# A change to a kernel

A Trainium2 kernel in raw Bass. Each change is traced through the code before it is run; then its result is given, and at the end why.

## The inputs

From the reference program:

~~~python
kernel_name = 'mk_early_fusion_d1_tok_img768_r4_755968'
~~~

The reference program's inputs, by name, type and shape:

~~~text
x: float32 [32, 64, 64, 3]
txt: float32 [32, 32, 192]
L0_tok_W: float32 [768, 192]
L0_tok_b: float32 [192]
L0_tok_pos_emb: float32 [16, 192]
L0_attn_Wq: float32 [192, 192]
L0_attn_bq: float32 [192]
L0_attn_Wk: float32 [192, 192]
L0_attn_bk: float32 [192]
L0_attn_Wv: float32 [192, 192]
L0_attn_bv: float32 [192]
L0_attn_Wo: float32 [192, 192]
L0_attn_bo: float32 [192]
L0_ffn_gate_w: float32 [8, 192]
L0_ffn_w13: float32 [8, 1024, 192]
L0_ffn_w2: float32 [8, 192, 512]
L0_ffn_norm_w: float32 [8, 192]
~~~

## The kernel

This version passes the check below. Parts that the changes do not touch are left out, as marked.

~~~python
from contextlib import ExitStack
import numpy as np
import concourse.bass as bass
from concourse import mybir
F32 = mybir.dt.float32
F32R = mybir.dt.float32r
BF16 = mybir.dt.bfloat16
U32 = mybir.dt.uint32
ALU = mybir.AluOpType
ACT = mybir.ActivationFunctionType
AX = mybir.AxisListType
P = 128
B, IMG, PATCH, CH = 32, 64, 16, 3
NPATCH = (IMG // PATCH) ** 2
PDIM = PATCH * PATCH * CH
PK = PDIM // P
NTXT = 32
S = NPATCH + NTXT
D = 192
D0, D1 = P, D - P
HEADS, HD = 12, 16
N = B * S
HALF = 64
GROUPS = 4
GT = 3
GP = 4
NT = GROUPS * GT
NPAIR = GROUPS * GP
GTOK = GT * P
E, H = 8, 512
MH = H // P
CAP = -(-5 * 2 * N // (4 * E))
CC, CR = 4, CAP // 4
ROW = D + E + 3
W_COL, ID_COL, RSTD_COL, RMS_COL = D, D + E, D + E + 1, D + E + 2
SPP = E * CAP // P
FAR = 1.0e5
LN_EPS, RMS_EPS = 1e-5, 1e-6
# ... lines 39 to 46 stand in the diff
SMALL = SPARE0 + SPP
# ... lines 48 to 57 left out
        at = (np.arange(P) + i * P) % S
# ... lines 59 to 62 left out
    for lo in (0, HALF):
# ... lines 64 to 81 left out
def projected(j):
    i, g = j % GP, j // GP
    t = {2: GT * g, 3: GT * g + 1, 0: GT * g - 1}.get(i)
    return t if t is not None and 0 <= t < NT else None
def last_tile(j):
# ... lines 87 to 93 stand in the diff
        def sb(name, shape, dt=F32):
            return ctx.enter_context(nc.sbuf_tensor(name, shape, dt))
        def sem(name):
            return ctx.enter_context(nc.semaphore(name))
        idle_sb = sb("idle_sb", [P, 512], BF16)
        ident_sb = sb("ident_sb", [P, P])
        rope_sb = sb("rope_sb", [P, GT, 2, D])
        mask_sb = sb("mask_sb", [P, S])
        maskb_sb = sb("maskb_sb", [P, S], BF16)
        identb_sb = sb("identb_sb", [P, P], BF16)
        small_sb = sb("small_sb", [P, SMALL])
        orderf_sb = sb("orderf_sb", [P, P])
        before_sb = sb("before_sb", [P, P], BF16)
        every_sb = sb("every_sb", [P, P], BF16)
# ... lines 108 to 115 stand in the diff
        wv0_sb = sb("wv0_sb", [P, D])
        wv1_sb = sb("wv1_sb", [D1 + 1, D])
        wo0_sb = sb("wo0_sb", [P, D + E])
        wo1_sb = sb("wo1_sb", [D1 + 1, D + E])
        wot0_sb = sb("wot0_sb", [P, D + 1])
        wot1_sb = sb("wot1_sb", [D1, D + 1])
        gate_sb = sb("gate_sb", [P, 2, E])
        gatec_sb = sb("gatec_sb", [P, 2, E])
        early = sb("early", [P, PK * B * NPATCH])
        patch_sb = early[:, :].rearrange("p (k n) -> p k n", k=PK)
        rawa_sb = early[:, 0:2 * H]
        rawb_sb = early[:, 2 * H:4 * H]
        blank = sb("blank", [P, SPP * ROW])
        zero_sb = blank[:, :].rearrange("p (a r) -> p a r", r=ROW)
# ... lines 130 to 137 left out
        zs = keys[0:CR, 0:E * CC * ROW].rearrange("p (e c r) -> p e c r", e=E, c=CC)
        h_all = sb("h_all", [P, NT, D])
# ... lines 140 to 155 left out
        pr = sb("pr", [P, 2, HEADS, HALF])
        pT = sb("pT", [P, 2, HEADS // 2, P])
        rden = sb("rden", [P, HEADS])
        att = sb("att", [P, D])
# ... lines 160 to 168 stand in the diff
        top = sb("top", [P, NT, E])
        choice = sb("choice", [P, NT, E], U32)
        chosen = sb("chosen", [P, GT, 2])
        hot = sb("hot", [P, GT, 2, E])
        hots = sb("hots", [P, GT, E], BF16)
        count = sb("count", [P, E])
        pos = sb("pos", [P, GT, E])
        posk = sb("posk", [P, GT, 2, E])
        pk = sb("pk", [P, GT * 2])
        base = sb("base", [P, GT * 2])
        over = sb("over", [P, GT * 2])
        gapd = sb("gapd", [P, GT])
        ratio = sb("ratio", [P, GT])
        total = sb("total", [P, GT])
        wts = sb("wts", [P, GT, 2])
        wk = sb("wk", [P, GT, 2, E])
        slot = sb("slot", [P, NT * 2], U32)
        wah = sb("wah", [P, 2, 2 * H], F32R)
        wal = sb("wal", [P, 2, 2 * H], F32R)
        wbh = sb("wbh", [P, 2, 2 * H], F32R)
        wbl = sb("wbl", [P, 2, 2 * H], F32R)
# ... lines 190 to 196 left out
        sc = [ctx.enter_context(nc.psum_tensor(f"scores{i}", [P, 2, 512], F32)) for i in range(2)]
        b4 = ctx.enter_context(nc.psum_tensor("bank4", [P, 512], F32))
        b5 = ctx.enter_context(nc.psum_tensor("bank5", [P, 512], F32))
        b6 = ctx.enter_context(nc.psum_tensor("bank6", [P, 512], F32))
        b7 = ctx.enter_context(nc.psum_tensor("bank7", [P, 512], F32))
# ... lines 202 to 208 stand in the diff
        s_rope = [sem(f"rope_phase{i}_in") for i in range(GT)]
        s_mask = sem("mask_in"); s_order = sem("order_in")
        s_wv = [sem("wv0_in"), sem("wv1_in")]
        s_wo = [sem("wo0_in"), sem("wo1_in")]
        s_wot = [sem("wot0_in"), sem("wot1_in")]
        s_gatew = [sem("gate0_in"), sem("gate1_in")]
        s_ptok_in = sem("patch_tokens_placed")
# ... lines 216 to 224 stand in the diff
        s_xn = sem("xn_ready"); s_xt = sem("xn_turned"); s_xT = sem("xT_ready")
        s_qkp = sem("qk_product"); s_std = sem("std1_ready"); s_rot = sem("rope_parts")
# ... lines 227 to 229 left out
        s_sc = sem("scores"); s_mx = sem("maximum_ready"); s_sh = sem("scores_shifted"); s_exp = sem("exp_ready")
# ... lines 231 to 237 stand in the diff
        s_gap = sem("logit_gap"); s_ratio = sem("ratio_ready"); s_slot = sem("slot_ready")
        s_disp = sem("slots_written")
        s_raw = [sem("w13_in_even"), sem("w13_in_odd")]; s_w2 = [sem("w2_in_even"), sem("w2_in_odd")]
        s_nw = [sem(f"norm_w{i}_in") for i in range(3)]
        s_zs = [sem(f"rows_of_expert{e}_in") for e in range(E)]
        s_zn = sem("z_scaled"); s_zt = sem("z_turned"); s_zh = sem("z_high"); s_z = sem("z_ready")
        s_wh = sem("weights_high"); s_wl = sem("weights_rest")
        s_up = sem("up_product"); s_silu = sem("silu_ready"); s_hT = sem("hidden_ready")
        s_down = sem("down_product"); s_xw = sem("x_weighted"); s_yw = sem("y_weighted")
        s_tok = sem("token_index"); s_add = sem("added")
        block = ctx.enter_context(nc.Block())
# ... lines 249 to 261 stand in the diff
            sp.dma_start(wot0_sb[:, :], wot[0:P, :]).then_inc(s_wot[0], 16)
            sp.dma_start(wot1_sb[:, :], wot[P:D, :]).then_inc(s_wot[1], 16)
            sp.dma_start(wo0_sb[:, 0:D], wo[0:P, :]).then_inc(s_wo[0], 16)
# ... lines 265 to 278 left out
            def load_w13(e):
                at = s_raw[e % 2]
                sp.dma_start(rawa_sb, w13[e * D:e * D + P, :]).then_inc(at, 16)
                for lo in (0, D1):
                    sp.dma_start(rawb_sb[lo:lo + D1, :], w13[e * D + P:(e + 1) * D, :]).then_inc(at, 16)
            def load_w2(e):
                sp.dma_start(w2_sb[:, e % 2, :, :],
                             w2[e * H:(e + 1) * H, :].rearrange("(m p) d -> p m d", p=P)).then_inc(s_w2[e % 2], 16)
            load_w13(0)
            load_w2(0)
# ... lines 289 to 320 stand in the diff
                pe.transpose(bank[0:D1, P:2 * P], xn[:, D0:D], ident_sb[:, :]).then_inc(s_xt, 1)
# ... lines 322 to 398 left out
            def project(t):
                pe.wait_ge(s_oT, pairs_for(t))
                g, lo = (t // GT) % 2, (t % GT) * P
                pe.matmul(b6[:, 0:D + E], oT0[:, g, lo:lo + P], wo0_sb[:, :], start=True, stop=False)
# ... lines 403 to 408 stand in the diff
                        pe.matmul(bank[:, i * E:(i + 1) * E], every_sb[:, :], hots[:, q, :], start=(q == 0), stop=False)
                    pe.matmul(bank[:, i * E:(i + 1) * E], before_sb[:, :], hots[:, i, :], start=(i == 0), stop=True)
                for q in range(n):
# ... lines 412 to 430 stand in the diff
            pe.wait_ge(s_patch_rest, 16)
# ... lines 432 to 464 stand in the diff
                    v_product(j)
# ... lines 466 to 477 left out
                if i == 1:
                    v_product(j)
# ... lines 480 to 496 stand in the diff
                    pe.wait_ge(s_z, 2 * e)
                for n, bank in enumerate((b4, b5)):
                    for c in range(CC):
                        mm = pe.transpose(bank[:, c * CR:(c + 1) * CR], zn[:, c, n * P:(n + 1) * P],
                                          ident_sb[0:CR, 0:CR])
                    mm.then_inc(s_zt, 1)
            def expert(e):
# ... lines 504 to 543 left out
                else:
# ... lines 545 to 550 left out
                    pe.wait_ge(s_hT, MH * (e + 1))
                    for c in range(2):
# ... lines 553 to 575 stand in the diff
                act.copy(xT0[:, g, lo:lo + P], bank[:, 0:P])
                act.copy(xT1[0:D1, g, lo:lo + P], bank[0:D1, P:2 * P]).then_inc(s_xT, 1)
# ... lines 578 to 616 left out
            def weight(b):
# ... lines 618 to 625 stand in the diff
            for j in range(NPAIR + 1):
# ... lines 627 to 632 stand in the diff
                        act.wait_ge(s_wog, 1)
                        act.copy((wo0_sb, wo1_sb)[n][:, D:D + E], b6[0:w, n * E:(n + 1) * E]).then_inc(s_wogc, 1)
# ... lines 635 to 644 left out
                if i in (1, 2) and j < NPAIR:
# ... lines 646 to 659 stand in the diff
                if e >= 2:
                    act.wait_ge(s_up, MH * (e - 1))
# ... lines 662 to 674 stand in the diff
                    act.wait_ge(s_yw, CC * e)
                for c in range(CC):
                    ins = act.mul(xw[:, c, :], zs[:, e, c, 0:D], zs[:, e, c, W_COL + e:W_COL + e + 1])
# ... lines 678 to 685 stand in the diff
                    act.wait_ge(s_up, MH * e + m + 1)
                    if e >= 1 or m >= 2:
                        act.wait_ge(s_hT, MH * e + m - 1)
# ... lines 689 to 696 left out
        def _(dve):
# ... lines 698 to 702 left out
            dve.memset(vbd[:, :, :, :, :, :], 0.0).then_inc(s_pre, 1)
# ... lines 704 to 722 stand in the diff
                for t in tiles:
                    ins = dve.bn_stats(stats[:, t - lo, :], h_all[:, t, :])
                stat[0] += 1
                ins.then_inc(s_stat, 1)
                dve.wait_ge(s_stat, stat[0])
                for t in tiles:
                    ins = dve.bn_aggr(mv[:, t, :], stats[:, t - lo, :])
                stat[0] += 1
                ins.then_inc(s_stat, 1)
                dve.wait_ge(s_stat, stat[0])
                dve.tensor_scalar(ve1[:, lo:hi], mv[:, lo:hi, 1], LN_EPS, None, ALU.add).then_inc(s_var1, 1)
            def deviation(tiles, n):
                lo, hi = tiles[0], tiles[-1] + 1
                dve.wait_ge(s_rstd1, n + 1)
                dve.tensor_tensor(std1[:, lo:hi], ve1[:, lo:hi], rstd1[:, lo:hi], ALU.mult).then_inc(s_std, 1)
            def norm1(t):
                if t >= 1:
                    dve.wait_ge(s_xt, t)
                dve.tensor_scalar(xn[:, :], h_all[:, t, :], mv[:, t:t + 1, 0], rstd1[:, t:t + 1],
                                  ALU.subtract, ALU.mult).then_inc(s_xn, 1)
            def rotate(t):
# ... lines 744 to 759 left out
                for k in range(2):
                    ins = dve.tensor_tensor(rs4[:, :, :, k], pairs[:, :, :, 1 - k],
# ... lines 762 to 786 left out
            def link(ins):
# ... lines 788 to 815 stand in the diff
                    dve.wait_ge(s_slot, b)
                dve.wait_ge(s_choice, hi)
                link(dve.tensor_copy(chosen[:, 0:n, :], choice[:, lo:hi, 0:2]))
                ex = small_sb[:, EXP0:EXP0 + E].unsqueeze(1).to_broadcast([P, 2 * n, E])
                link(dve.tensor_tensor(hot[:, 0:n, :, :].rearrange("p a b e -> p (a b) e"), ex,
# ... lines 821 to 851 stand in the diff
                dve.tensor_tensor(h_all[:, t, :], sc[t // 2][:, t % 2, 0:D], h_all[:, t, :], ALU.add).then_inc(s_hin, 1)
                dve.wait_ge(s_hin, t + 1)
                statistics((t,), t)
# ... lines 855 to 881 stand in the diff
                if j < NPAIR:
                    shift(j)
                t = projected(j - 1)
                if t is not None:
# ... lines 886 to 918 stand in the diff
                    dve.wait_ge(s_zt, 2 * e)
                dve.tensor_copy(tok[:, e, :], zs[:, e, :, ID_COL]).then_inc(s_tok, 1)
                rms = zs[:, e, :, RMS_COL:RMS_COL + 1]
# ... lines 922 to 934 stand in the diff
                dve.scalar_tensor_tensor(z0l[:, par, :], b4[:, 0:CAP], nw0_sb[:, e:e + 1],
                                         z0h[:, par, :].bitcast(F32), ALU.mult, ALU.subtract).then_inc(s_z, 1)
                dve.wait_ge(s_zh, 2 * e + 2)
                low = z1[D1:P, par, :]
                dve.scalar_tensor_tensor(low, b5[D1:P, 0:CAP], nw1_sb[D1:P, e:e + 1],
                                         low.bitcast(F32), ALU.mult, ALU.subtract).then_inc(s_z, 1)
# ... lines 941 to 948 stand in the diff
                more = e + 1 < E
# ... lines 950 to 973 left out
        def _(pool):
            pool.memset(keys[:, 0:4 * 4 * GTOK], 0.0).then_inc(s_kzero, 1)
            def rstd(tiles, n):
                lo, hi = tiles[0], tiles[-1] + 1
                pool.wait_ge(s_var1, n + 1)
                pool.tensor_tensor(rstd1[:, lo:hi], ve1[:, lo:hi], small_sb[:, POW0:POW0 + hi - lo],
                                   ALU.pow).then_inc(s_rstd1, 1)
            def rotated(t):
                pool.wait_ge(s_rot, t + 1)
                if t >= 1:
                    pool.wait_ge(s_kt, t)
                pool.tensor_tensor(kk[:, 0:D], rc[:, D:2 * D], rs[:, D:2 * D], ALU.add)
                pool.tensor_tensor(kk[:, D:2 * P], rc[:, D + D0:2 * D], rs[:, D + D0:2 * D], ALU.add).then_inc(s_k, 1)
                if t >= 1:
                    pool.wait_ge(s_qt, t)
                def four(x):
                    return x[:, 0:P].rearrange("p (j par d) -> p par j d", par=2, d=HD)
                def two(x):
                    return x[:, P:D].rearrange("p (j par d) -> p par j d", par=2, d=HD)
                pool.tensor_tensor(qp[:, 0:288].rearrange("p (par x) -> p par x", x=144)[:, :, 0:P].rearrange(
                    "p par (j x) -> p par j x", x=32)[:, :, :, 0:HD], four(rc), four(rs), ALU.add)
                pool.tensor_tensor(qp[:, 256:416].rearrange("p (par x) -> p par x", x=80)[:, :, 0:64].rearrange(
# ... lines 996 to 1020 stand in the diff
            pool.wait_ge(s_ids, 1)
# ... lines 1022 to 1032 stand in the diff
                    pool.wait_ge(s_disp, 16)
# ... lines 1034 to 1036 left out
            for e in range(E):
# ... lines 1038 to 1040 left out
                for c in range(CC):
                    pool.wait_ge(s_yw, CC * e + c + 1)
                    pool.indirect_dma_start(
                        out=out, out_offset=bass.IndirectOffsetOnAxis(ap=tok[:, e, c:c + 1], axis=0),
# ... lines 1045 to 1051 stand in the diff
           L0_ffn_norm_w):
    import concourse.bacc as bacc
    from concourse.bass_utils import run_bass_kernel_spmd
    g = IMG // PATCH
# ... lines 1056 to 1067 stand in the diff
            np.concatenate([a["L0_attn_bq"], a["L0_attn_bk"], np.zeros(E, np.float32)])[None, :]], axis=0),
# ... lines 1069 to 1087 left out
~~~

## The check

Each version is built for the chip and then run in the instruction-level simulator with its race detector on. The run must end, and the outputs must be finite and agree with the reference within bounds. A version can fail by a data race, a semaphore race, a deadlock, NaN or inf, wrong values, a read of memory that it has not written, or a refusal by the build. The simulator fills memory that was never written with NaN and refuses most reads of bytes that still belong to an earlier tile.

## Change 1, to the kernel above

~~~diff
--- before.py
+++ after.py
@@ -39,8 +39,8 @@
 assert CAP == 480 and N == 1536 and GTOK == 2 * S * GP
 ORDER = [0, 2, 4, 6, 1, 3, 5, 7, 8, 10, 9, 11]
 VCOLS = np.concatenate([np.arange(h * HD, (h + 1) * HD) for h in ORDER])
-SCATTERED = {5: (0,), 6: (1,), 7: (2,), 9: (3,), 10: (4,), 11: (5,), 13: (6, 7), 14: (8,), 16: (9, 10, 11)}
-BATCHES = [(0, 1, 2), (3, 4, 5), (6, 7, 8), (9, 10), (11,)]
+SCATTERED = {5: (0,), 6: (1,), 7: (2,), 9: (3,), 10: (4,), 11: (5,), 13: (6, 7), 14: (8,), 15: (9,), 16: (11,)}
+BATCHES = [(0, 1, 2), (3, 4, 5), (6, 7, 8), (9,), (10,), (11,)]
 EXP0, POW0 = 0, E
 IDS0 = POW0 + 3
 SPARE0 = IDS0 + NT
@@ -87,7 +87,7 @@
     return GT * (j // GP) + min(j % GP, GT - 1)
 def pairs_for(t):
     return GP * (t // GT) + t % GT + 2
-def build(nc, patches, hinit, posb, tokb, tokw, wqkg, wv, wo, wot, gate, w13, w2, normw,
+def build(nc, patches, hinit, posw, tokw, wqkg, wv, wo, wot, gate, w13, w2, normw,
           rope, mask, small, order, ident, out):
     slots = nc.dram_tensor("slots", (E * CAP, ROW), F32, kind="Internal").ap()
     with ExitStack() as ctx:
@@ -108,8 +108,7 @@
         place_sb = sb("place_sb", [P, GTOK])
         mean_sb = sb("mean_sb", [P, P])
         tokw_sb = sb("tokw_sb", [P, PK, D])
-        posb_sb = sb("posb_sb", [P, D])
-        tokb_sb = sb("tokb_sb", [P, D])
+        posw_sb = sb("posw_sb", [NPATCH + 1, D + P])
         ptok_sb = sb("ptok_sb", [P, GROUPS, D])
         wqkg0_sb = sb("wqkg0_sb", [P, 2 * D + E])
         wqkg1_sb = sb("wqkg1_sb", [D1 + 1, 2 * D + E])
@@ -160,9 +159,9 @@
         oT0 = sb("oT0", [P, 2, GTOK])
         oT1 = sb("oT1", [D1 + 1, 2, GTOK])
         st2 = sb("st2", [P, 6])
-        mv2 = sb("mv2", [P, 2])
+        mv2 = sb("mv2", [P, 2, 2])
         vp = sb("vp", [P, 2, 2])
-        iv = sb("iv", [P, 1])
+        pw = sb("pw", [P, NT, 2])
         rows = sb("rows", [P, NT, ROW])
         gx = sb("gx", [P, NT, E])
         lg = sb("lg", [P, NT, E])
@@ -202,7 +201,7 @@
         up_bank = [sc[0][:, 0, :], sc[0][:, 1, :], sc[1][:, 0, :], sc[1][:, 1, :]]
         s_idle = sem("idle_operand_ready")
         s_patch = sem("patches_in"); s_patch_rest = sem("other_patches_in")
-        s_tokw = sem("tokw_in"); s_posb = sem("posb_in"); s_tokb = sem("tokb_in")
+        s_tokw = sem("tokw_in"); s_posw = sem("posw_in")
         s_h0 = sem("first_text_in"); s_h = sem("other_text_in")
         s_ident = sem("ident_in"); s_small = sem("small_in")
         s_wqkg = [sem("wqkg0_in"), sem("wqkg1_in")]
@@ -216,9 +215,9 @@
         s_kzero = sem("keys_zeroed"); s_zeroed = sem("rows_zeroed"); s_zero = sem("zero_ready")
         s_ids = sem("ids_ready")
         s_h_out = sem("h_out")
-        s_pe_tok = sem("patch_product"); s_posum = sem("pos_bias_sum"); s_ptok = sem("patch_tokens_ready")
+        s_pe_tok = sem("patch_product"); s_ptok = sem("patch_tokens_ready")
         s_place = sem("place_ready"); s_placed = sem("first_patches_placed"); s_hin = sem("first_h_ready")
-        s_pre = sem("vector_pre_step"); s_ready = sem("buffers_ready"); s_maskb = sem("mask_bf16")
+        s_pre = sem("vector_pre_step"); s_ready = sem("buffers_ready"); s_maskb = sem("mask_bf16"); s_before = sem("order_bf16")
         s_gmean = sem("gate_mean"); s_gatec = sem("gate_centred"); s_wog = sem("output_gate_product")
         s_wogc = sem("output_gate_copied")
         s_stat = sem("statistics1"); s_var1 = sem("variance1_ready"); s_rstd1 = sem("rstd1_ready")
@@ -231,7 +230,7 @@
         s_pt = sem("probs_turned"); s_pT = sem("pT_ready")
         s_pv = sem("values_product"); s_den = sem("denominator"); s_att = sem("attention_ready")
         s_ot = sem("attention_turned"); s_oT = sem("oT_ready"); s_proj = sem("projection")
-        s_res = sem("residual_added"); s_lg = sem("logits_ready"); sC = sem("vector_step_C")
+        s_res = sem("residual_added"); s_lg = sem("logits_ready"); sC = sem("vector_step_C"); s_st2 = sem("statistics2"); s_diff = sem("logit_difference"); s_asg = sem("assign_step")
         s_vp2 = sem("variance2_ready"); s_pw = sem("rstd2_rms_ready"); s_row = sem("row_ready")
         s_top = sem("logits_sorted"); s_choice = sem("choice_ready")
         sR = sem("vector_step_R"); s_hots = sem("hots_ready"); s_pos = sem("positions"); s_posr = sem("positions_read")
@@ -249,13 +248,14 @@
         @block.sync
         def _(sp):
             sp.dma_start(patch_sb[:, :, 0:P], patches[:, :, 0:P]).then_inc(s_patch, 16)
-            sp.dma_start(tokw_sb[:, :, :], tokw).then_inc(s_tokw, 16)
+            sp.dma_start(posw_sb[:, :], posw).then_inc(s_posw, 16)
             sp.dma_start(wqkg0_sb[:, :], wqkg[0:P, :]).then_inc(s_wqkg[0], 16)
             sp.dma_start(wqkg1_sb[:, :], wqkg[P:D + 1, :]).then_inc(s_wqkg[1], 16)
             ro = rope.rearrange("p (i a d) -> p i a d", i=GT, a=2)
-            for i in range(GT):
+            for i in range(2):
                 sp.dma_start(rope_sb[:, i, :, :], ro[:, i, :, :]).then_inc(s_rope[i], 16)
             sp.dma_start(patch_sb[:, :, P:4 * P], patches[:, :, P:4 * P]).then_inc(s_patch_rest, 16)
+            sp.dma_start(rope_sb[:, 2, :, :], ro[:, 2, :, :]).then_inc(s_rope[2], 16)
             sp.dma_start(h_all[:, GT:NT, :], hinit[:, GT:NT, :]).then_inc(s_h, 16)
             sp.dma_start(wv0_sb[:, :], wv[0:P, :]).then_inc(s_wv[0], 16)
             sp.dma_start(wv1_sb[:, :], wv[P:D + 1, :]).then_inc(s_wv[1], 16)
@@ -289,32 +289,37 @@
             load_w2(1)
             ho = out[0:N, :].rearrange("(t p) d -> p t d", p=P)
             def residual(lo, hi):
-                sp.wait_ge(s_row, hi)
+                sp.wait_ge(s_row, 2 * hi)
                 sp.dma_start(ho[:, lo:hi, :], h_all[:, lo:hi, :]).then_inc(s_h_out, 16)
+            def load_rows(e):
+                sp.dma_start(zs[:, e, :, :],
+                             slots[e * CAP:(e + 1) * CAP, :].rearrange("(c p) r -> p c r", p=CR)).then_inc(s_zs[e], 16)
             residual(0, 6)
             residual(6, 9)
+            sp.wait_ge(s_wl, 2)
+            load_w13(1)
             sp.wait_ge(s_disp, 32 * NT + 16)
-            for e in range(E):
-                sp.dma_start(zs[:, e, :, :],
-                             slots[e * CAP:(e + 1) * CAP, :].rearrange("(c p) r -> p c r", p=CR)).then_inc(s_zs[e], 16)
-                if e == 0:
-                    residual(9, NT)
-            for e in range(1, E):
+            load_rows(0)
+            load_rows(1)
+            residual(9, NT)
+            load_rows(2)
+            for e in range(2, E):
                 sp.wait_ge(s_wl, 2 * e)
                 load_w13(e)
-                if e >= 2:
-                    sp.wait_ge(s_down, 2 * (e - 1))
-                    load_w2(e)
+                sp.wait_ge(s_down, 2 * (e - 1))
+                load_w2(e)
+                if e + 1 < E:
+                    load_rows(e + 1)
         @block.tensor
         def _(pe):
-            def stay_warm(n):
+            def stay_warm(n, bank):
                 for _ in range(n):
-                    pe.matmul(sc[0][:, 0, :], idle_sb[:, 0:P], idle_sb[:, :], start=True, stop=True)
+                    pe.matmul(bank[:, :], idle_sb[:, 0:P], idle_sb[:, :], start=True, stop=True)
             def patch_product(g, bank):
                 for k in range(PK):
-                    mm = pe.matmul(bank[:, 0:D], patch_sb[:, k, g * P:(g + 1) * P], tokw_sb[:, k, :],
-                                   start=(k == 0), stop=(k == PK - 1))
-                mm.then_inc(s_pe_tok, 1)
+                    pe.matmul(bank[:, 0:D], patch_sb[:, k, g * P:(g + 1) * P], tokw_sb[:, k, :],
+                              start=(k == 0), stop=False)
+                pe.matmul(bank[:, 0:D], posw_sb[:, D:D + P], posw_sb[:, 0:D], start=False, stop=True).then_inc(s_pe_tok, 1)
             def turn_x(t, bank):
                 pe.wait_ge(s_xn, t + 1)
                 pe.transpose(bank[:, 0:P], xn[:, 0:D0], ident_sb[:, :])
@@ -403,6 +408,8 @@
                 pe.matmul(b6[:, 0:D + E], oT1[:, g, lo:lo + P], wo1_sb[:, :], start=False, stop=True).then_inc(s_proj, 1)
             def positions(b, bank):
                 pe.wait_ge(s_hots, b + 1)
+                if b == 0:
+                    pe.wait_ge(s_before, 1)
                 n = len(BATCHES[b])
                 for i in range(n):
                     for q in range(i):
@@ -412,19 +419,21 @@
                     mm = pe.matmul(bank[:, n * E:(n + 1) * E], every_sb[:, :], hots[:, q, :], start=(q == 0), stop=(q == n - 1))
                 mm.then_inc(s_pos, 1)
             pe.wait_ge(s_idle, 1)
-            stay_warm(12)
+            stay_warm(10, b6)
             pe.wait_ge(s_patch, 16)
             pe.wait_ge(s_tokw, 16)
+            pe.wait_ge(s_posw, 16)
             patch_product(0, b7)
             pe.wait_ge(s_ptok, 1)
             pe.wait_ge(s_place, 1)
             for t in range(GT):
                 pe.matmul(sc[t // 2][:, t % 2, 0:D], place_sb[:, t * P:(t + 1) * P], ptok_sb[:, 0, :],
                           start=True, stop=True).then_inc(s_placed, 1)
-            pe.wait_ge(s_ident, 16)
+            stay_warm(5, b6)
             turn_x(0, b7)
             pe.wait_ge(s_wqkg[0], 16)
             pe.wait_ge(s_wqkg[1], 16)
+            stay_warm(2, b6)
             pe.wait_ge(s_ready, 1)
             qk_product(0)
             turn_x(1, b5)
@@ -432,33 +441,33 @@
             patch_product(1, sc[1][:, 1, :])
             turn_qk(0)
             qk_product(1)
-            patch_product(2, b6)
-            pe.wait_ge(s_hin, 3)
-            patch_product(3, sc[0][:, 0, :])
-            for n in range(2):
-                pe.wait_ge(s_gatew[n], 16)
-                pe.wait_ge(s_wot[n], 16)
-            pe.wait_ge(s_hin, 3)
-            pe.matmul(sc[0][:, 1, 0:E], mean_sb[:, :], gate_sb[:, 0, :], start=True, stop=False)
-            pe.matmul(sc[0][:, 1, 0:E], mean_sb[0:D1, :], gate_sb[0:D1, 1, :], start=False, stop=True).then_inc(s_gmean, 1)
-            for n in range(2):
-                pe.wait_ge(s_wv[n], 16)
+            def centre_gate():
+                for n in range(2):
+                    pe.wait_ge(s_gatew[n], 16)
+                pe.matmul(sc[1][:, 0, 0:E], mean_sb[:, :], gate_sb[:, 0, :], start=True, stop=False)
+                pe.matmul(sc[1][:, 0, 0:E], mean_sb[0:D1, :], gate_sb[0:D1, 1, :], start=False, stop=True).then_inc(s_gmean, 1)
+            def gate_behind_output():
+                for n in range(2):
+                    pe.wait_ge(s_wot[n], 16)
+                for n, (w, cols) in enumerate(((P, slice(0, P)), (D1 + 1, slice(P, D + 1)))):
+                    o = b6[0:w, n * E:(n + 1) * E]
+                    pe.matmul(o, wot0_sb[:, cols], gatec_sb[:, 0, :], start=True, stop=False)
+                    mm = pe.matmul(o, wot1_sb[:, cols], gatec_sb[0:D1, 1, :], start=False, stop=True)
+                mm.then_inc(s_wog, 1)
             pe.wait_ge(s_maskb, 1)
             for j in range(NPAIR + 1):
                 i = j % GP
                 xt, qk, qkt = front(j)
                 back = j >= 1
-                if j == 0:
+                if j == 1:
                     pe.wait_ge(s_ptok, GROUPS)
                     pe.wait_ge(s_gatec, 2)
                 if j < NPAIR:
                     scores(j)
+                if j == 0:
+                    patch_product(2, b6)
                 if j == 1:
-                    for n, (w, cols) in enumerate(((P, slice(0, P)), (D1 + 1, slice(P, D + 1)))):
-                        o = b6[0:w, n * E:(n + 1) * E]
-                        pe.matmul(o, wot0_sb[:, cols], gatec_sb[:, 0, :], start=True, stop=False)
-                        mm = pe.matmul(o, wot1_sb[:, cols], gatec_sb[0:D1, 1, :], start=False, stop=True)
-                    mm.then_inc(s_wog, 1)
+                    gate_behind_output()
                 if back:
                     turn_probs(j - 1)
                 if i == 2 and j < NPAIR:
@@ -480,17 +489,25 @@
                     if j >= GP:
                         pe.wait_ge(s_qT, GT * (j // GP + 1))
                         positions(j // GP - 1, b4)
-                if j == NPAIR:
-                    positions(3, b4)
+                if j >= NPAIR - 1:
+                    if j == NPAIR:
+                        pe.wait_ge(s_posr, 4)
+                    positions(j - 12, b4)
                 if back:
                     turn_attention(j - 1)
                 if i in (0, 3) and j < NPAIR:
+                    if j == 0:
+                        for n in range(2):
+                            pe.wait_ge(s_wv[n], 16)
                     v_product(j)
+                if j == 0:
+                    centre_gate()
+                    patch_product(3, sc[1][:, 1, :])
                 t = projected(j)
                 if t is not None:
                     project(t)
                 if j == NPAIR:
-                    positions(4, b5)
+                    positions(5, b5)
             def turn(e):
                 pe.wait_ge(s_zn, e + 1)
                 if e >= 1:
@@ -553,23 +570,25 @@
                         down(c, (3,), banks[c][0:CR, 0:D]).then_inc(s_down, 1)
                     for c in range(2, CC):
                         down(c, range(MH), banks[c][0:CR, 0:D]).then_inc(s_down, 1)
-            stay_warm(34)
+            stay_warm(28, up_bank[0])
             pe.wait_ge(s_disp, 32 * NT + 16)
-            stay_warm(20)
+            stay_warm(16, up_bank[0])
             turn(0)
             for e in range(E):
                 expert(e)
         @block.scalar
         def _(act):
+            act.dma_start(tokw_sb[:, :, :], tokw).then_inc(s_tokw, 16)
+            act.dma_start(ident_sb[:, :], ident).then_inc(s_ident, 16)
             act.dma_start(h_all[:, 0:GT, :], hinit[:, 0:GT, :]).then_inc(s_h0, 16)
-            act.dma_start(posb_sb[:, :], posb).then_inc(s_posb, 16)
-            act.dma_start(tokb_sb[:, :], tokb).then_inc(s_tokb, 16)
-            act.dma_start(ident_sb[:, :], ident).then_inc(s_ident, 16)
             act.dma_start(small_sb[:, :], small).then_inc(s_small, 16)
             act.dma_start(mask_sb[:, :], mask).then_inc(s_mask, 16)
-            act.dma_start(orderf_sb[:, :], order).then_inc(s_order, 16)
             act.dma_start(gate_sb[:, 0, :], gate[0:P, :]).then_inc(s_gatew[0], 16)
             act.dma_start(gate_sb[0:D1, 1, :], gate[P:D, :]).then_inc(s_gatew[1], 16)
+            act.dma_start(orderf_sb[:, :], order).then_inc(s_order, 16)
+            def patch_tokens(g, bank):
+                act.wait_ge(s_pe_tok, g + 1)
+                act.copy(ptok_sb[:, g, :], bank[:, 0:D]).then_inc(s_ptok, 1)
             def copy_x(t, bank):
                 g, lo = (t // GT) % 2, (t % GT) * P
                 act.wait_ge(s_xt, t + 1)
@@ -618,8 +637,21 @@
                 n = len(BATCHES[b])
                 act.wait_ge(s_gap, b + 1)
                 act.activation(ratio[:, 0:n], gapd[:, 0:n], ACT.Exp).then_inc(s_ratio, 1)
+            def split_high(e, n):
+                par = e % 2
+                if n == 0:
+                    act.wait_ge(s_raw[par], 48 * (e // 2 + 1))
+                if e >= 2 and n == 0:
+                    act.wait_ge(s_up, MH * (e - 1))
+                act.copy((wah, wbh)[n][:, par, :], (rawa_sb, rawb_sb)[n]).then_inc(s_wh, 1)
+            patch_tokens(0, b7)
+            act.wait_ge(s_ident, 16)
+            act.copy(identb_sb[:, :], ident_sb[:, :])
+            act.wait_ge(s_mask, 16)
+            act.copy(maskb_sb[:, :], mask_sb[:, :]).then_inc(s_maskb, 1)
             copy_x(0, b7)
             copy_x(1, b5)
+            patch_tokens(1, sc[1][:, 1, :])
             act.wait_ge(s_kzero, 1)
             copy_q(0)
             copy_k(0)
@@ -627,6 +659,8 @@
                 i = j % GP
                 xt, qk, qkt = front(j)
                 back = j >= 1
+                if j == 0:
+                    patch_tokens(2, b6)
                 if j == 1:
                     for n, w in enumerate((P, D1 + 1)):
                         act.wait_ge(s_wo[n], 16)
@@ -646,14 +680,20 @@
                     copy_v(j)
                 if i == 1 and j >= GP:
                     weight(j // GP - 1)
-                if j == NPAIR:
-                    weight(3)
+                if j >= NPAIR - 1:
+                    weight(j - 12)
                 if back:
                     copy_attention(j - 1)
                 if i in (0, 3) and j < NPAIR:
                     copy_v(j)
+                if j == 0:
+                    patch_tokens(3, sc[1][:, 1, :])
+                    act.wait_ge(s_order, 16)
+                    act.copy(before_sb[:, :], orderf_sb[:, :]).then_inc(s_before, 1)
+                if j in (12, 13):
+                    split_high(0, j - 12)
                 if j == NPAIR:
-                    weight(4)
+                    weight(5)
             def prepare(e):
                 par = e % 2
                 act.wait_ge(s_zt, 2 * e + 1)
@@ -662,13 +702,6 @@
                 act.mul(z0h[:, par, :], b4[:, 0:CAP], nw0_sb[:, e:e + 1]).then_inc(s_zh, 1)
                 act.wait_ge(s_zt, 2 * e + 2)
                 act.mul(z1[:, par, :], b5[:, 0:CAP], nw1_sb[:, e:e + 1]).then_inc(s_zh, 1)
-            def split_high(e, n):
-                par = e % 2
-                if n == 0:
-                    act.wait_ge(s_raw[par], 48 * (e // 2 + 1))
-                if e >= 2 and n == 0:
-                    act.wait_ge(s_up, MH * (e - 1))
-                act.copy((wah, wbh)[n][:, par, :], (rawa_sb, rawb_sb)[n]).then_inc(s_wh, 1)
             def weigh_x(e):
                 act.wait_ge(s_zs[e], 16)
                 if e >= 1:
@@ -678,8 +711,6 @@
                 ins.then_inc(s_xw, 1)
             for n in range(3):
                 act.wait_ge(s_nw[n], 16)
-            for n in range(2):
-                split_high(0, n)
             prepare(0)
             for e in range(E):
                 for m in range(MH):
@@ -704,19 +735,13 @@
             dve.memset(count[:, :], 0.0)
             dve.memset(mean_sb[:, :], 1.0 / D)
             dve.memset(every_sb[:, :], 1.0)
+            dve.memset(pr[:, :, :, :], 0.0).then_inc(s_ready, 1)
             dve.wait_ge(s_pre, 2)
             dve.memset(vbd[0:HALF, :, :, :, 0, HD:HD + 1], 1.0)
             dve.memset(vbd[HALF:P, :, :, :, 1, HD:HD + 1], 1.0)
             dve.wait_ge(s_ident, 16)
             dve.tensor_copy(place_sb[:, :].rearrange("p (b s) -> p b s", s=S)[:, :, 0:NPATCH],
                             ident_sb[:, :].rearrange("p (b s) -> p b s", s=NPATCH)).then_inc(s_place, 1)
-            dve.wait_ge(s_posb, 16)
-            dve.wait_ge(s_tokb, 16)
-            dve.tensor_tensor(posb_sb[:, :], posb_sb[:, :], tokb_sb[:, :], ALU.add).then_inc(s_posum, 1)
-            dve.wait_ge(s_posum, 1)
-            def patch_tokens(g, bank):
-                dve.wait_ge(s_pe_tok, g + 1)
-                dve.tensor_tensor(ptok_sb[:, g, :], bank[:, 0:D], posb_sb[:, :], ALU.add).then_inc(s_ptok, 1)
             stat = [0]
             def statistics(tiles, n):
                 lo, hi = tiles[0], tiles[-1] + 1
@@ -788,28 +813,40 @@
                 steps[0] += 1
                 ins.then_inc(sC, 1)
                 dve.wait_ge(sC, steps[0])
+            def split_rest(e, n):
+                par = e % 2
+                dve.wait_ge(s_wh, 2 * e + n + 1)
+                if n == 0:
+                    dve.tensor_tensor(wal[:, par, :], rawa_sb, wah[:, par, :].bitcast(F32), ALU.subtract).then_inc(s_wl, 1)
+                else:
+                    dve.tensor_tensor(wbl[:, par, :], rawb_sb, wbh[:, par, :].bitcast(F32), ALU.subtract).then_inc(s_wl, 1)
             def residual(t):
                 dve.wait_ge(s_proj, t + 1)
                 ht = h_all[:, t, :]
                 dve.tensor_tensor(ht, b6[:, 0:D], ht, ALU.add).then_inc(s_res, 1)
                 dve.tensor_tensor(lg[:, t, :], b6[:, D:D + E], gx[:, t, :], ALU.add).then_inc(s_lg, 1)
                 dve.wait_ge(s_res, t + 1)
-                link(dve.bn_stats(st2[:, :], ht))
-                link(dve.bn_aggr(mv2[:, :], st2[:, :]))
+                dve.bn_stats(st2[:, :], ht).then_inc(s_st2, 1)
+                dve.wait_ge(s_lg, t + 1)
+                dve.max(top[:, t, :], lg[:, t, :]).then_inc(s_top, 1)
+                dve.wait_ge(s_st2, 2 * t + 1)
+                dve.bn_aggr(mv2[:, t % 2, :], st2[:, :]).then_inc(s_st2, 1)
+                dve.wait_ge(s_top, t + 1)
+                dve.max_index(choice[:, t, :], top[:, t, :], lg[:, t, :]).then_inc(s_choice, 1)
+                dve.wait_ge(s_st2, 2 * t + 2)
+                v = mv2[:, t % 2, 1:2]
                 if t >= 2:
                     dve.wait_ge(s_pw, t - 1)
-                link(dve.tensor_scalar(vp[:, t % 2, 0:1], mv2[:, 1:2], LN_EPS, None, ALU.add))
-                link(dve.reciprocal(iv[:, :], vp[:, t % 2, 0:1]))
-                dve.tensor_scalar(vp[:, t % 2, 1:2], iv[:, :], mv2[:, 1:2], RMS_EPS / 4, ALU.mult, ALU.add).then_inc(s_vp2, 1)
-                dve.wait_ge(s_lg, t + 1)
-                dve.max(top[:, t, :], lg[:, t, :]).then_inc(s_top, 1)
+                dve.tensor_scalar(vp[:, t % 2, 0:1], v, LN_EPS, None, ALU.add)
+                dve.tensor_scalar(vp[:, t % 2, 1:2], v, 1.0 + RMS_EPS / 4, LN_EPS * RMS_EPS / 4,
+                                  ALU.mult, ALU.add).then_inc(s_vp2, 1)
             def norm2(t):
-                dve.wait_ge(s_top, t + 1)
-                dve.max_index(choice[:, t, :], top[:, t, :], lg[:, t, :]).then_inc(s_choice, 1)
                 dve.wait_ge(s_pw, t + 1)
-                dve.tensor_scalar(rows[:, t, 0:D], h_all[:, t, :], mv2[:, 0:1], rows[:, t, RSTD_COL:RSTD_COL + 1],
+                dve.tensor_scalar(rows[:, t, 0:D], h_all[:, t, :], mv2[:, t % 2, 0:1], pw[:, t, 0:1],
                                   ALU.subtract, ALU.mult).then_inc(s_row, 1)
-            def route(b):
+                dve.scalar_tensor_tensor(rows[:, t, RMS_COL:RMS_COL + 1], pw[:, t, 1:2], vp[:, t % 2, 0:1], pw[:, t, 0:1],
+                                         ALU.mult, ALU.mult).then_inc(s_row, 1)
+            def pick(b):
                 tiles = BATCHES[b]
                 n, lo, hi = len(tiles), tiles[0], tiles[-1] + 1
                 if b >= 1:
@@ -821,31 +858,53 @@
                                        chosen[:, 0:n, :].rearrange("p a b -> p (a b)").unsqueeze(2).to_broadcast([P, 2 * n, E]),
                                        ALU.is_equal))
                 dve.tensor_tensor(hots[:, 0:n, :], hot[:, 0:n, 0, :], hot[:, 0:n, 1, :], ALU.add).then_inc(s_hots, 1)
-                link(dve.tensor_tensor(gapd[:, 0:n], top[:, lo:hi, 1], top[:, lo:hi, 0], ALU.subtract))
-                dve.tensor_tensor(gapd[:, 0:n], gapd[:, 0:n], rows[:, lo:hi, RSTD_COL], ALU.mult).then_inc(s_gap, 1)
+                dve.tensor_tensor(gapd[:, 0:n], top[:, lo:hi, 1], top[:, lo:hi, 0], ALU.subtract).then_inc(s_diff, 1)
+            def scale_gap(b):
+                tiles = BATCHES[b]
+                n, lo, hi = len(tiles), tiles[0], tiles[-1] + 1
+                dve.wait_ge(s_diff, b + 1)
+                dve.wait_ge(s_pw, hi)
+                dve.tensor_tensor(gapd[:, 0:n], gapd[:, 0:n], pw[:, lo:hi, 0], ALU.mult).then_inc(s_gap, 1)
+            def route(b):
+                pick(b)
+                scale_gap(b)
             def assign(b, bank):
                 tiles = BATCHES[b]
                 n, lo, hi = len(tiles), tiles[0], tiles[-1] + 1
                 dve.wait_ge(s_pos, b + 1)
-                link(dve.tensor_tensor(pos[:, 0:n, :], bank[:, 0:n * E].rearrange("p (a e) -> p a e", e=E),
-                                       count[:, :].unsqueeze(1).to_broadcast([P, n, E]), ALU.add))
-                dve.tensor_tensor(count[:, :], bank[:, n * E:(n + 1) * E], count[:, :], ALU.add).then_inc(s_posr, 1)
-                link(dve.tensor_tensor(posk[:, 0:n, :, :], hot[:, 0:n, :, :],
-                                       pos[:, 0:n, :].unsqueeze(2).to_broadcast([P, n, 2, E]), ALU.mult))
-                link(dve.tensor_reduce(pk[:, 0:2 * n], posk[:, 0:n, :, :].rearrange("p a b e -> p (a b) e"), AX.X, ALU.add))
+                dve.tensor_tensor(pos[:, 0:n, :], bank[:, 0:n * E].rearrange("p (a e) -> p a e", e=E),
+                                  count[:, :].unsqueeze(1).to_broadcast([P, n, E]), ALU.add).then_inc(s_asg, 1)
+                dve.wait_ge(s_ratio, b + 1)
+                dve.tensor_scalar(total[:, 0:n], ratio[:, 0:n], 1.0, None, ALU.add).then_inc(s_asg, 1)
+                at = 8 * b
+                dve.wait_ge(s_asg, at + 1)
+                dve.tensor_tensor(posk[:, 0:n, :, :], hot[:, 0:n, :, :],
+                                  pos[:, 0:n, :].unsqueeze(2).to_broadcast([P, n, 2, E]), ALU.mult).then_inc(s_asg, 1)
+                dve.wait_ge(s_asg, at + 2)
+                dve.reciprocal(wts[:, 0:n, 0], total[:, 0:n]).then_inc(s_asg, 1)
+                dve.wait_ge(s_asg, at + 3)
+                dve.tensor_reduce(pk[:, 0:2 * n], posk[:, 0:n, :, :].rearrange("p a b e -> p (a b) e"), AX.X,
+                                  ALU.add).then_inc(s_asg, 1)
+                dve.wait_ge(s_asg, at + 4)
+                dve.tensor_tensor(wts[:, 0:n, 1], wts[:, 0:n, 0], ratio[:, 0:n], ALU.mult).then_inc(s_asg, 1)
+                dve.wait_ge(s_asg, at + 5)
                 dve.scalar_tensor_tensor(base[:, 0:2 * n], chosen[:, 0:n, :].rearrange("p a b -> p (a b)"), float(CAP),
                                          pk[:, 0:2 * n], ALU.mult, ALU.add)
-                link(dve.tensor_scalar(over[:, 0:2 * n], pk[:, 0:2 * n], float(CAP), FAR, ALU.is_ge, ALU.mult))
+                dve.tensor_scalar(over[:, 0:2 * n], pk[:, 0:2 * n], float(CAP), FAR, ALU.is_ge, ALU.mult).then_inc(s_asg, 1)
+                dve.wait_ge(s_asg, at + 6)
+                dve.tensor_tensor(wk[:, 0:n, :, :], hot[:, 0:n, :, :],
+                                  wts[:, 0:n, :].unsqueeze(3).to_broadcast([P, n, 2, E]), ALU.mult).then_inc(s_asg, 1)
+                dve.wait_ge(s_asg, at + 7)
                 dve.tensor_tensor(slot[:, 2 * lo:2 * hi], over[:, 0:2 * n], base[:, 0:2 * n], ALU.add)
-                dve.wait_ge(s_ratio, b + 1)
-                link(dve.tensor_scalar(total[:, 0:n], ratio[:, 0:n], 1.0, None, ALU.add))
-                link(dve.reciprocal(wts[:, 0:n, 0], total[:, 0:n]))
-                link(dve.tensor_tensor(wts[:, 0:n, 1], wts[:, 0:n, 0], ratio[:, 0:n], ALU.mult))
-                link(dve.tensor_tensor(wk[:, 0:n, :, :], hot[:, 0:n, :, :],
-                                       wts[:, 0:n, :].unsqueeze(3).to_broadcast([P, n, 2, E]), ALU.mult))
+                dve.wait_ge(s_asg, at + 8)
                 dve.tensor_tensor(rows[:, lo:hi, W_COL:W_COL + E], wk[:, 0:n, 0, :], wk[:, 0:n, 1, :],
                                   ALU.add).then_inc(s_slot, 1)
-            patch_tokens(0, b7)
+                dve.tensor_tensor(count[:, :], bank[:, n * E:(n + 1) * E], count[:, :], ALU.add).then_inc(s_posr, 1)
+            def route_last(t, b, bank):
+                pick(b)
+                scale_gap(b)
+                norm2(t)
+                assign(b, bank)
             dve.wait_ge(s_h0, 16)
             for t in range(GT):
                 dve.wait_ge(s_placed, t + 1)
@@ -855,27 +914,12 @@
                 if t == 1:
                     dve.wait_ge(s_rstd1, 1)
                     norm1(0)
-            dve.memset(pr[:, :, :, :], 0.0).then_inc(s_ready, 1)
             for t in range(GT):
                 deviation((t,), t)
-            dve.wait_ge(s_std, GT)
             norm1(1)
             rotate(0)
-            patch_tokens(1, sc[1][:, 1, :])
-            dve.wait_ge(s_mask, 16)
-            dve.wait_ge(s_ident, 16)
-            dve.tensor_copy(maskb_sb[:, :], mask_sb[:, :])
-            dve.tensor_copy(identb_sb[:, :], ident_sb[:, :]).then_inc(s_maskb, 1)
-            patch_tokens(2, b6)
+            norm1(2)
             rotate(1)
-            patch_tokens(3, sc[0][:, 0, :])
-            norm1(2)
-            dve.wait_ge(s_gmean, 1)
-            for n in range(2):
-                w = (P, D1)[n]
-                dve.tensor_tensor(gatec_sb[0:w, n, :], gate_sb[0:w, n, :], sc[0][0:w, 1, 0:E], ALU.subtract).then_inc(s_gatec, 1)
-            dve.wait_ge(s_order, 16)
-            dve.tensor_copy(before_sb[:, :], orderf_sb[:, :])
             for j in range(NPAIR + 1):
                 i, g = j % GP, j // GP
                 xt, qk, qkt = front(j)
@@ -886,33 +930,39 @@
                     norm2(t)
                 if i == 1 and j >= GP:
                     route(g - 1)
-                if j == NPAIR:
-                    route(3)
-                if i == 1 and g + 1 < GROUPS:
-                    if g == 0:
-                        dve.wait_ge(s_ptok_in, 16 * (GTOK // S))
-                    statistics(range(GT * (g + 1), GT * (g + 2)), GT + g)
-                    deviation(range(GT * (g + 1), GT * (g + 2)), GT + g)
+                if j >= NPAIR - 1:
+                    route(j - 12)
+                if 2 <= j <= GROUPS:
+                    deviation(range(GT * (j - 1), GT * j), GT + j - 2)
                 if j >= 1:
                     divide(j - 1)
+                if 1 <= j < GROUPS:
+                    if j == 1:
+                        dve.wait_ge(s_ptok_in, 16 * (GTOK // S))
+                    statistics(range(GT * j, GT * (j + 1)), GT + j - 1)
                 nxt = front(j + 1)[0]
                 if nxt is not None:
                     if nxt % GT == 0:
-                        dve.wait_ge(s_std, GT + nxt // GT)
+                        dve.wait_ge(s_rstd1, GT + nxt // GT)
                     norm1(nxt)
                 if i == 1 and j >= GP:
                     assign(g - 1, b4)
-                if j == NPAIR:
-                    assign(3, b4)
+                if j >= NPAIR - 1:
+                    assign(j - 12, b4)
                 if qk is not None:
                     rotate(qk)
+                if j == 0:
+                    dve.wait_ge(s_gmean, 1)
+                    for n in range(2):
+                        w = (P, D1)[n]
+                        dve.tensor_tensor(gatec_sb[0:w, n, :], gate_sb[0:w, n, :], sc[1][0:w, 0, 0:E], ALU.subtract).then_inc(s_gatec, 1)
                 t = projected(j)
                 if t is not None:
                     residual(t)
+                if j in (13, 14):
+                    split_rest(0, j - 13)
                 if j == NPAIR:
-                    norm2(t)
-                    route(4)
-                    assign(4, b5)
+                    route_last(NT - 1, 5, b5)
             def scale(e):
                 dve.wait_ge(s_zs[e], 16)
                 if e >= 1:
@@ -922,13 +972,6 @@
                 dve.tensor_tensor(zn[:, :, 0:D], zs[:, e, :, 0:D], rms.to_broadcast([CR, CC, D]), ALU.mult)
                 dve.tensor_tensor(zn[:, :, D:2 * P], zs[:, e, :, D0:D], rms.to_broadcast([CR, CC, D1]),
                                   ALU.mult).then_inc(s_zn, 1)
-            def split_rest(e, n):
-                par = e % 2
-                dve.wait_ge(s_wh, 2 * e + n + 1)
-                if n == 0:
-                    dve.tensor_tensor(wal[:, par, :], rawa_sb, wah[:, par, :].bitcast(F32), ALU.subtract).then_inc(s_wl, 1)
-                else:
-                    dve.tensor_tensor(wbl[:, par, :], rawb_sb, wbh[:, par, :].bitcast(F32), ALU.subtract).then_inc(s_wl, 1)
             def z_rest(e):
                 par = e % 2
                 dve.wait_ge(s_zh, 2 * e + 1)
@@ -941,8 +984,6 @@
             def weigh(e, c, o):
                 dve.scalar_tensor_tensor(yw[:, c, :], o, zs[:, e, c, W_COL + e:W_COL + e + 1], xw[:, c, :],
                                          ALU.mult, ALU.add).then_inc(s_yw, 1)
-            for n in range(2):
-                split_rest(0, n)
             scale(0)
             z_rest(0)
             for e in range(E):
@@ -996,25 +1037,26 @@
                     "p par (j x) -> p par j x", x=32)[:, :, :, 0:HD], two(rc), two(rs), ALU.add).then_inc(s_q, 1)
             def power2(t):
                 pool.wait_ge(s_vp2, t + 1)
-                pool.tensor_tensor(rows[:, t, RSTD_COL:RSTD_COL + 2], vp[:, t % 2, :], small_sb[:, POW0:POW0 + 2],
+                pool.tensor_tensor(pw[:, t, :], vp[:, t % 2, :], small_sb[:, POW0:POW0 + 2],
                                    ALU.pow).then_inc(s_pw, 1)
             def scatter(t):
                 pool.wait_ge(s_slot, [t in tiles for tiles in BATCHES].index(True) + 1)
-                pool.wait_ge(s_row, t + 1)
+                pool.wait_ge(s_row, 2 * (t + 1))
                 for k in range(2):
                     pool.indirect_dma_start(
                         out=slots, out_offset=bass.IndirectOffsetOnAxis(ap=slot[:, 2 * t + k:2 * t + k + 1], axis=0),
                         in_=rows[:, t, :], in_offset=None,
                         bounds_check=E * CAP - 1, oob_is_err=False).then_inc(s_disp, 16)
+            pool.memset(zero_sb[:, 0:SPP // 2, :], 0.0).then_inc(s_zeroed, 1)
             pool.wait_ge(s_small, 16)
             for t in range(GT):
                 rstd((t,), t)
             pool.tensor_copy(rows[:, :, ID_COL], small_sb[:, IDS0:IDS0 + NT]).then_inc(s_ids, 1)
             rotated(0)
-            pool.memset(zero_sb, 0.0).then_inc(s_zeroed, 1)
-            pool.wait_ge(s_zeroed, 1)
+            pool.memset(zero_sb[:, SPP // 2:, :], 0.0).then_inc(s_zeroed, 1)
+            rotated(1)
+            pool.wait_ge(s_zeroed, 2)
             pool.tensor_copy(zero_sb[:, :, ID_COL], small_sb[:, SPARE0:SPARE0 + SPP]).then_inc(s_zero, 1)
-            rotated(1)
             pool.wait_ge(s_zero, 1)
             pool.wait_ge(s_ptok_in, 16 * (GTOK // S))
             pool.dma_start(slots.rearrange("(p r) c -> p r c", p=P), zero_sb).then_inc(s_disp, 16)
@@ -1022,11 +1064,13 @@
             for j in range(NPAIR + 1):
                 i, g = j % GP, j // GP
                 xt, qk, qkt = front(j)
-                if i == 1 and g + 1 < GROUPS:
-                    rstd(range(GT * (g + 1), GT * (g + 2)), GT + g)
                 if qk is not None:
                     rotated(qk)
+                if 1 <= j < GROUPS:
+                    rstd(range(GT * j, GT * (j + 1)), GT + j - 1)
                 t = projected(j)
+                if j == NPAIR:
+                    scatter(NT - 2)
                 if t is not None:
                     power2(t)
                 if j == GP + 1:
@@ -1045,7 +1089,7 @@
                         in_=yw[:, c, :], in_offset=None,
                         bounds_check=N + CAP - 1, oob_is_err=True, compute_op=ALU.add).then_inc(s_add, 16)
             pool.wait_ge(s_add, 64 * E)
-_INS = ["patches", "hinit", "posb", "tokb", "tokw", "wqkg", "wv", "wo", "wot", "gate", "w13", "w2", "normw",
+_INS = ["patches", "hinit", "posw", "tokw", "wqkg", "wv", "wo", "wot", "gate", "w13", "w2", "normw",
         "rope", "mask", "small", "order", "ident"]
 def kernel(x, txt, L0_tok_W, L0_tok_b, L0_tok_pos_emb, L0_attn_Wq, L0_attn_bq, L0_attn_Wk, L0_attn_bk,
            L0_attn_Wv, L0_attn_bv, L0_attn_Wo, L0_attn_bo, L0_ffn_gate_w, L0_ffn_w13, L0_ffn_w2,
@@ -1056,12 +1100,12 @@
     a = {k: np.asarray(v) for k, v in locals().copy().items() if isinstance(v, np.ndarray) or hasattr(v, "dtype")}
     flat = a["x"].reshape(B, g, PATCH, g, PATCH, CH).transpose(2, 4, 5, 0, 1, 3).reshape(PK, P, B * NPATCH)
     hinit = np.concatenate([np.zeros((B, NPATCH, D), np.float32), a["txt"]], axis=1)
+    pattern = np.concatenate([np.tile(np.eye(NPATCH, dtype=np.float32), (1, P // NPATCH)), np.ones((1, P), np.float32)], axis=0)
     wo = np.concatenate([a["L0_attn_Wo"][VCOLS], a["L0_attn_bo"][None, :]], axis=0)
     arrays = {
         "patches": flat.transpose(1, 0, 2),
         "hinit": hinit.reshape(NT, P, D).transpose(1, 0, 2),
-        "posb": np.tile(a["L0_tok_pos_emb"], (P // NPATCH, 1)),
-        "tokb": np.tile(a["L0_tok_b"][None, :], (P, 1)),
+        "posw": np.concatenate([np.concatenate([a["L0_tok_pos_emb"], a["L0_tok_b"][None, :]], axis=0), pattern], axis=1),
         "tokw": a["L0_tok_W"].reshape(PK, P, D).transpose(1, 0, 2),
         "wqkg": np.concatenate([
             np.concatenate([a["L0_attn_Wq"], a["L0_attn_Wk"], a["L0_ffn_gate_w"].T], axis=1),
~~~

### Trace

1. The hunks, in order.
 - SCATTERED and BATCHES: (9,10) splits into (9,), (10,), giving six batches.
 - `posb`/`tokb` become `posw_sb [17, 320]`.
 - `mv2` gains a parity axis, `iv` goes, and `pw [P, NT, 2]` is new.
 - Semaphores s_posw, s_before, s_st2, s_diff and s_asg are added; s_posb, s_tokb and s_posum go.
 - SP: rope phase 2 is loaded later, w13(1) earlier, expert rows are staggered, and s_row counts double.
 - PE: warm-ups move to b6, the position bias becomes a matmul, patch products 2 and 3 and the gate mean move into j=0, and positions get six batches.
 - ACT: takes over patch_tokens, maskb, identb and before_sb, and runs split_high(0) earlier.
 - DVE: s_ready comes earlier, two s_std waits go, and residual, norm2, route and assign are rewritten.
 - Pool: power2 writes `pw`, scatter waits on 2(t+1), and rstd and the zero memset move.
 - Host: posw is built.

2. Is the position matmul right? lhsT is `posw_sb[:, D:D + P]` with K=17 and M=128; rhs is `[17, 192]`. Row n<16 of the pattern is 1 where p%16=n, and row 16 is all ones. The result adds pos_emb[p%16] + tok_b, as the tiled tensors did. Start is on k=0 and stop on the last matmul, in one bank. `pe.wait_ge(s_posw, 16)` precedes it.

3. Banks at start-up. b7 holds product 0; ACT reads it and raises s_ptok to 1, which PE awaits before turn_x(0, b7). Product 1 uses sc[1][1]. Product 3 reuses that bank at j=0, behind scores(0), whose q and k copies follow patch_tokens(1) on ACT. The gate mean uses sc[1][0]; DVE's read of placed tile 2 precedes rotate(0), which feeds scores(0). scores(1) comes after `wait_ge(s_ptok, GROUPS)` and `wait_ge(s_gatec, 2)`. The b6 gate product at j=1 is behind the same waits. v_product's bank is left out.

4. Does dropping `pe.wait_ge(s_ident, 16)` expose turn_x? DVE waits s_ident before place_sb and increments s_place and s_xn later, and PE waits on both. The vbd ones now follow s_ready, but they precede s_place in DVE order, which PE awaits. Both close.

5. Statistics now run at j=1,2,3 with n=3,4,5, and Pool rstd runs at the same j after rotated(qk). Could norm1(3) at j=1 wait for an rstd stuck behind a rotated that needs a later DVE rotate? last_tile gives 0,1,2,2,3, and tiles 0 and 1 are rotated before the loop, so tile 2 fits j=0 and tile 3 fits j=2. That would leave no qk at j=1. front itself is left out, so this is only consistent. The thresholds 4, 5, 6 match three single increments plus three group increments.

6. Two s_std waits are removed from DVE. std1 is written by deviation, but its reader is in left-out lines. The Trainium skill's page on VectorE warns that a same-engine read-after-write needs a semaphore. Whether the reader has its own wait cannot be seen, so this stays a risk and not a finding.

7. Assign counting: the increments are pos, total, posk, reciprocal, pk, wts1, over and wk, which is eight, matching `at = 8 * b`. Each consumer waits for its producer: posk at+1, reciprocal at+2, pk at+3, wts1 at+4, base and over at+5, wk at+6, slot at+7, rows at+8. The count update comes last. positions(4) waits s_posr 4. Before assign(5), DVE runs residual(11) and the links of pick(5), all behind the count update of assign(4) on its queue, and waits for them. That closes.

8. Tail: projected(14)=9, projected(15)=10, projected(16)=11. j=15 runs norm2(9), then batch 3. j=16 runs norm2(10), batch 4, residual(11), then batch 5. Pool at j=16 does scatter(10), needing s_slot 5 and s_row 22, both raised before residual(11) on DVE. power2(11) follows, then scatter(11), needing s_slot 6 and s_row 24. No cycle appears. Dispatches total 16 + 24·16 = 32·NT + 16.

9. Who writes each column of `rows` now? ROW = 192+8+3 = 203.
 - Columns 0..191: norm2.
 - Columns 192..199: the write in assign that raises s_slot.
 - Column 200 (ID_COL): Pool's `tensor_copy(rows[:, :, ID_COL], ...)`.
 - Column 202 (RMS_COL): the new scalar_tensor_tensor.
 - Column 201 (RSTD_COL): formerly `rows[:, t, RSTD_COL:RSTD_COL + 2]` in power2. The target is now `pw[:, t, :]`.

 In the printed lines nothing writes column 201 any more. Gap and norm2 reads were moved to pw[..., 0], so the compute side is consistent.

10. Does anything still read column 201? scatter(t) has `in_=rows[:, t, :]`, the full 203 columns. The first is scatter(0) at Pool j=5. It carries 4 unwritten bytes per partition into `slots`, and load_rows brings them into zs. ROW, RSTD_COL and the slots shape are unchanged. Could an earlier fill cover it? The printed DVE memsets touch count, mean_sb, every_sb, pr and vbd. `rows` is its own sb allocation, not a view of early or blank. Lines 698 to 702 are left out, but the old code wrote all five column groups and needed no fill there.

11. Would the stray value reach arithmetic? zs is read at 0:D, W_COL+e, ID_COL and RMS_COL, never at 201. Outputs could stay finite, so the failure is the read of never-written SBUF by the scatter and not a wrong result.

12. Variance algebra: vp0 = v+eps and vp1 = v(1+r)+eps·r, with r = RMS_EPS/4. The RMS factor came from v/(v+eps)+r = vp1/vp0. With both powers −1/2, pw1·vp0·pw0 = sqrt(vp0/vp1), which equals the old value. mv2 and vp parity are guarded by s_pw, and the norm2 read of vp[..., 0] is ordered through s_pw.

13. Weighing: banks, counts and tail order close as far as printed. The std1 ordering rests on unseen lines. The missing writer of RSTD_COL stands on the printed lines, and scatter(0) meets it on every schedule unless a left-out line fills `rows`. The forecast is a read of never-written memory at the first row scatter.

Verdict before the run: it reads memory that it has not written, or goes out of bounds (chance of passing: 21 in 100).

### Result

The version read memory that it had not written, or went out of bounds.

~~~text
RuntimeError: Attempt to read data for sbuf tensor rows (id: 61) accessed memory that's partially uninitialized
~~~

## Trying a fix

Steps 9 and 10 found it: sbuf tensor `rows` is "partially uninitialized" because column 201, RSTD_COL, lost its writer to `pw`, while `scatter` sends all of `rows[:, t, :]`. While `scatter` sends all of `rows[:, t, :]`, the repair must write that column before `s_ids`; a Pool fill leaves ROW and every view unchanged.

~~~diff
--- before.py
+++ after.py
@@ -1052,4 +1052,5 @@
             for t in range(GT):
                 rstd((t,), t)
+            pool.memset(rows[:, :, RSTD_COL], 0.0)
             pool.tensor_copy(rows[:, :, ID_COL], small_sb[:, IDS0:IDS0 + NT]).then_inc(s_ids, 1)
             rotated(0)
~~~

The memset fills column 201 for all twelve tiles, ahead of the copy that raises `s_ids`, and Pool waits for `s_ids` before its loop and any row scatter. No other writer touches the column, and no count or space total changes. The remaining risk is a fault after the first scatter, in the new batches, the staggered expert loads or the `std1` ordering; it weighs moderately. Chance of passing: 82 in 100.

The patched version passed the check.

The run confirms that column 201 was the gap and that nothing later in the check fails; the patched version was not run on a chip. The fill cures the fault, since every byte that `scatter` sends is now written. It costs one more Pool instruction ahead of `rotated(0)`, and a column that no printed computation uses still travels through `slots` and `zs`. The zeros carry no meaning: the fill gives the column defined bytes and does not restore the old value. Writing it in `norm2`, before that tile's last `s_row` increment, would serve too, so the write does not have to come before `s_ids`, as the try said; it has to come before that tile's scatter.

## Why change 1 failed

The rule is the checker's: a DMA's read of SBUF bytes that were never written is refused, whether or not the value is used later. Before the change, `power2` wrote two neighbouring columns of each row with one instruction, so the full-width send was covered.

On a chip the stray four bytes per partition would be copied along. The printed reads of `zs` do not take them, so by the printed code only the checker objects.

The trace in hindsight. Step 9 decided it by listing a writer for each column of `rows`, and step 10 tied the gap to the full-row read. Step 1 is too broad about the warm-ups: those of 10, 5 and 2 use `b6`, but those of 28 and 16 stay on `up_bank[0]`, which is the old `sc[0][:, 0, :]`. The counts hold on recount: eight `s_asg` increments per batch, and 16 + 24·16 = 400 = 32·NT + 16. Step 5 leaned on the left-out `front`, step 6 on the left-out reader of `std1`, step 10 partly on lines 698 to 702, and step 12 assumed exponents of −1/2 that are not printed. Step 12's guard of `mv2` by `s_pw` is not the wait in `residual`, where `bn_aggr` writes `mv2[:, t % 2, :]` before the line `dve.wait_ge(s_pw, t - 1)`; it is the `s_pw` wait in `norm2(t - 1)`, which stands before `residual(t)` in DVE order. `dve.wait_ge(s_st2, 2 * t + 1)` before `bn_aggr` covers that reuse too: the count comes from `bn_stats` in `residual(t)`, and `norm2(t - 2)` stands before `residual(t)` in DVE order; the `s_pw` wait in `residual` stands before the writes to `vp`. The message settles that no left-out line fills `rows` completely. The patched version also leaves those two `s_std` waits out, so the `std1` doubt caused no failure in the simulator.

To carry over. When a change redirects a write out of a packed row, list the writer of every column and compare the list with every column that a later DMA or other instruction still reads.
